# A change to a kernel

A Trainium2 kernel in raw Bass. Each change is traced through the code before it is run; then its result is given, and at the end why.

## The inputs

From the reference program:

~~~python
kernel_name = 'mk_adj_preln_d4_adj_r2_51e902'
~~~

The reference program's inputs, by name, type and shape:

~~~text
x: float32 [32, 256, 256]
adj: int32 [256, 256]
L0_gnn_W: float32 [256, 256]
L0_gnn_a_src: float32 [256]
L0_gnn_a_dst: float32 [256]
L1_gnn_W_heads: float32 [4, 256, 256]
L1_gnn_a_heads: float32 [4, 512]
L1_gnn_W_out: float32 [1024, 256]
L1_gnn_a_out: float32 [512]
L1_gnn_w1: float32 [256, 256]
L1_gnn_b1: float32 [256]
L1_gnn_w2: float32 [256, 256]
L1_gnn_b2: float32 [256]
L1_gnn_ln_gamma: float32 [256]
L1_gnn_ln_beta: float32 [256]
L2_gnn_W: float32 [256, 512]
L2_gnn_b: float32 [256]
L3_gnn_Wq: float32 [256, 256]
L3_gnn_bq: float32 [256]
L3_gnn_Wk: float32 [256, 256]
L3_gnn_bk: float32 [256]
L3_gnn_Wv: float32 [256, 256]
L3_gnn_bv: float32 [256]
L3_gnn_Wo: float32 [256, 256]
L3_gnn_bo: float32 [256]
~~~

## The kernel

This version passes the check below. Parts that the changes do not touch are left out, as marked.

~~~python
from contextlib import ExitStack
import concourse.bass as bass
from concourse import mybir
f32 = mybir.dt.float32
f32r = mybir.dt.float32r
i32 = mybir.dt.int32
ALU = mybir.AluOpType
ACT = mybir.ActivationFunctionType
AX = mybir.AxisListType
P = 128
NB, N, D = 32, 256, 256
T = N // P
K = D // P
# ... lines 14 to 20 stand in the diff
SLOPE = [0.2] + [0.01] * (H1 + 1)
GATS = 2 + H1
ROUNDS = GATS + H3
SCALE = float(DH) ** -0.5
LN0, LN1, LNF, LN2, LN3 = range(5)
NLN = 5
TURN = {LN0: 0, LN1: 1, LN2: 2, LN3: 3}
def slot_steps():
    def norm(n):
        out = [("stats", n), ("coef", n), ("norm", n)]
        return out + ([("turn", n), ("hi", n), ("lo", n)] if n in TURN else [])
    def soften(g):
        return [("dst", g), ("dmax", g), ("leak", g), ("logit", g), ("prob", g)]
# ... lines 34 to 63 left out
def build(nc, x, adj, W0, a0s, a0d, W1, a1, WO1, aO1, w1, b1, w2, b2, gam, bet, W2, b2g,
          Wq, bq, Wk, bk, Wv, bv, Wo, bo, out):
    with ExitStack() as ctx:
# ... lines 67 to 70 left out
        def per_slot(name, shape, dt=f32):
            return [sb(f"{name}{s}", shape, dt) for s in range(SLOTS)]
        def sems(name):
            return [sem(f"{name}{s}") for s in range(SLOTS)]
        ident = sb("ident", [P])
        w0h, w0l = sb("w0h", [K, D + 2], f32r), sb("w0l", [K, D + 2], f32r)
        w1h, w1l = sb("w1h", [K, H1 * D], f32r), sb("w1l", [K, H1 * D], f32r)
        a1h, a1l = sb("a1h", [K, 2 * H1], f32r), sb("a1l", [K, 2 * H1], f32r)
        wout = sb("wout", [H1 * K, D + 2])
        wup, wdown = sb("wup", [K, D]), sb("wdown", [K, D])
        w2h, w2l = sb("w2h", [K, 2 * D], f32r), sb("w2l", [K, 2 * D], f32r)
        wqh, wql = sb("wqh", [K, D], f32r), sb("wql", [K, D], f32r)
        wkh, wkl = sb("wkh", [K, D], f32r), sb("wkl", [K, D], f32r)
        wvh, wvl = sb("wvh", [K, D], f32r), sb("wvl", [K, D], f32r)
        woT = sb("woT", [K, D])
        mask = sb("mask", [T, N])
        adjT = sb("adjT", [T, N], f32r)
        deg = sb("deg", [T])
# ... lines 89 to 91 left out
        gamb, betb, bob = sb("gamb", [D]), sb("betb", [D]), sb("bob", [D])
        bcol = sb("bcol", [4 * K])
# ... lines 94 to 101 stand in the diff
        VE, NM, RS, NMR = (per_slot(n, [T]) for n in ("VE", "NM", "RS", "NMR"))
        VAL = per_slot("VAL", [T, H1 * D])
        SD = per_slot("SD", [T, 2 * H1])
# ... lines 105 to 130 stand in the diff
        set_dve, set_pool, set_pe = sem("set_dve"), sem("set_pool"), sem("set_pe")
        reducing = sem("reducing")
# ... lines 133 to 152 stand in the diff
            return [[(name, s, late, arg) for name, arg in steps] for s in group]
        def walk(eng, handlers):
# ... lines 155 to 159 left out
            with eng.Fori(0, ITERS - 1) as it:
                run(merge(tag(second, GA, 0) + tag(first, GB, 0)), it)
                run(merge(tag(first, GA, 1) + tag(second, GB, 0)), it)
            run(merge(tag(second, GA, 0) + tag(first, GB, 0)), ITERS - 1)
            run(merge(tag(second, GB, 0)), ITERS - 1)
        def wait(eng, s_, it, per_pass, n):
            eng.wait_ge(s_, it * per_pass + n)
        raw = {n: ET[0][:, 2 * j:2 * j + 2, :] for j, n in enumerate(("Wq", "Wk", "Wv", "Wo"))}
# ... lines 168 to 180 stand in the diff
                 (w2h, w2l, slice(0, D)), (w2h, w2l, slice(D, 2 * D)), (woT, None, whole)]
        TURN_SRC = [adjf[:, :, :], raw["Wq"], raw["Wk"], raw["Wv"], raw2[:, :, 0:D], raw2[:, :, D:2 * D], raw["Wo"]]
# ... lines 183 to 186 left out
        with nc.Block() as block:
            @block.sync
            def _(sp):
                def bc(v):
                    return v.partition_broadcast(P)
                g0 = [(adji, adj.rearrange("(t p) n -> p t n", p=P)),
                      (wup[:, :, :], w1.rearrange("(t p) n -> p t n", p=P)),
# ... lines 194 to 203 left out
                g3 = [(degb[:, 0, :], bc(b2g)), (degb[:, 1, :], bc(b2g)), (ffnb[:, :], bc(b2)),
                      (gamb[:, :], bc(gam)), (betb[:, :], bc(bet)), (bob[:, :], bc(bo))]
                g3 += [(brow[2 * j:2 * j + 2, :], v.rearrange("(t p) -> t p", p=P)) for j, v in enumerate((b1, bq, bk, bv))]
                for j, g in enumerate((g0, g1, g2, g3)):
                    for dst, src in g:
                        sp.dma_start(dst, src).then_inc(w_in[j], 16)
                w_counts.extend(16 * len(g) for g in (g0, g1, g2, g3))
                def rows(dram, it, s):
                    return dram[bass.ds(it * SLOTS + s, 1), :, :].rearrange("a (t p) d -> p (a t) d", p=P)
                for s in range(SLOTS):
                    sp.dma_start(X[s][:, :, :], rows(x, 0, s)).then_inc(x_in[s], 16)
                with sp.Fori(0, ITERS - 1) as it:
                    for s in range(SLOTS):
                        wait(sp, xb_up[s], it, 3, 3)
# ... lines 218 to 227 stand in the diff
            def _(pool):
                pool.memset(ident[:, :], 0.0).then_inc(set_pool, 1)
# ... lines 230 to 232 left out
                pool.affine_select(out=ident[:, :], in_=ident[:, :], compare_op=ALU.not_equal, fill=1.0,
                                   base=0, pattern=[[-1, P]], channel_multiplier=1).then_inc(set_pool, 1)
                pool.wait_ge(set_dve, SET_ALL)
                def coef(s, it, n):
                    wait(pool, stats[s], it, NLN, n + 1)
                    pool.tensor_tensor(NM[s][:, :], zero[:, :], MV[s][:, :, 0], ALU.subtract)
                    pool.tensor_scalar(VE[s][:, :], MV[s][:, :, 1], EPS, 1.0, ALU.add, ALU.mult)
                    pool.drain()
# ... lines 241 to 248 stand in the diff
                        add_bias(s, it, 2)
                def add_bias(s, it, j):
                    for t in range(T):
                        b = (betb[:, :], degb[:, t, :], bob[:, :])[j]
# ... lines 253 to 267 stand in the diff
                act.wait_ge(set_dve, SET_ALL)
                def norm(s, it, n):
                    wait(act, coef_up[s], it, NLN, n + 1)
                    f = ACT.Identity if n == LNF else ACT.Relu
                    src = Y if n == LNF else X
                    for t in range(T):
                        ins = act.activation(HN[s][:, t, :], src[s][:, t, :], f, bias=NMR[s][:, t:t + 1],
# ... lines 275 to 344 stand in the diff
            @block.vector
            def _(dve):
                count = [0]
                def mark(ins):
                    count[0] += 1
                    ins.then_inc(set_dve, 1)
                def split(hi, lo, src):
                    mark(dve.tensor_copy(hi, src))
                    dve.wait_ge(set_dve, count[0])
                    mark(dve.tensor_tensor(lo, src, hi.bitcast(f32), ALU.subtract))
                dve.wait_ge(w_in[0], w_counts[0])
                mark(dve.tensor_copy(adjf[:, :, :], adji))
# ... lines 357 to 370 left out
                for t in range(K):
                    for j in range(2):
                        dot(WA[:, t, j:j + 1], raw0[:, t, :], a0b[:, j, :])
                        for h in range(H1):
                            dot(WA1[:, t, j * H1 + h:j * H1 + h + 1], raw1[:, t, h * D:(h + 1) * D], av[:, 2 * h + j, :])
                for t in range(H1 * K):
                    for j in range(2):
                        dot(wout[:, t, D + j:D + j + 1], wout[:, t, 0:D], aOb[:, j, :])
                split(w0h[:, :, 0:D], w0l[:, :, 0:D], raw0)
                split(w0h[:, :, D:D + 2], w0l[:, :, D:D + 2], WA[:, :, :])
# ... lines 381 to 391 stand in the diff
                    elif hi is adjT:
                        mark(dve.tensor_copy(adjT[:, :, :], src))
                    else:
# ... lines 395 to 401 stand in the diff
                    if n == LN0:
                        wait(dve, x_in[s], it, 16, 16)
                    src = Y if n == LNF else X
                    for t in range(T):
                        dve.bn_stats(ST[s][:, t, :], src[s][:, t, :])
                    dve.drain()
                    for t in range(T):
                        ins = dve.bn_aggr(MV[s][:, t, :], ST[s][:, t, :])
# ... lines 410 to 429 stand in the diff
                        wait(dve, prob_up[s], it, ROUNDS, g)
# ... lines 431 to 437 stand in the diff
                    dve.drain()
                    dve.tensor_tensor(U[s][:, :], NDM[s][:, :], SD[s][:, :, h], ALU.subtract)
                    dve.drain()
                    dve.scalar_tensor_tensor(NMX[s][:, :], U[s][:, :], SLOPE[g], U[s][:, :], ALU.mult, ALU.min)
                def logit(s, it, g):
# ... lines 443 to 449 stand in the diff
                    wait(dve, prob_up[s], it, ROUNDS, r + 1)
                    ins = dve.reciprocal(RI[r % 2][s][:, :], SUM[r % 2][s][:, :])
                    if r == 0:
                        dve.drain()
                        ins = dve.tensor_tensor(RI[0][s][:, :], RI[0][s][:, :], linked[:, :], ALU.mult)
                    ins.then_inc(rinv_up[s], 1)
                def x0(s, it, _):
# ... lines 457 to 465 stand in the diff
                    if e:
# ... lines 467 to 520 stand in the diff
                def onorm(s, it, h):
                    r = GATS + h
                    rinv(s, it, r)
# ... lines 524 to 537 stand in the diff
                           "elu": elu, "eT": eT, "ysum": ysum, "x1": x1, "mlo": mlo, "self": own, "x2": x2,
                           "ks": ks, "smax": smax, "onorm": onorm, "done": finish})
            @block.tensor
            def _(pe):
                pe.wait_ge(set_pool, 4)
# ... lines 543 to 549 stand in the diff
                    if n > 2:
                        pe.wait_ge(set_dve, TURN_MARKS[n - 3])
# ... lines 552 to 563 stand in the diff
                def three(bank, stat, mov):
                    ops = [(k, a, b) for k in range(K) for a, b in ((0, 0), (0, 1), (1, 0))]
                    for n, (k, a, b) in enumerate(ops):
                        last = pe.matmul(bank, stat(a, k), mov(b, k), start=(n == 0), stop=(n == len(ops) - 1))
                    return last
                def turn(s, it, n):
# ... lines 570 to 576 stand in the diff
                    return lambda a, k: (HH, HL)[a][s][:, k, t * P:(t + 1) * P]
                def h_all(s):
                    return lambda a, k: (HH, HL)[a][s][:, k, :]
                def proj(s, it, p):
# ... lines 581 to 726 stand in the diff
_INS = ['x', 'adj', 'L0_gnn_W', 'L0_gnn_a_src', 'L0_gnn_a_dst', 'L1_gnn_W_heads', 'L1_gnn_a_heads', 'L1_gnn_W_out',
# ... lines 728 to 745 left out
~~~

## The check

Each version is built for the chip and then run in the instruction-level simulator with its race detector on. The run must end, and the outputs must be finite and agree with the reference within bounds. A version can fail by a data race, a semaphore race, a deadlock, NaN or inf, wrong values, a read of memory that it has not written, or a refusal by the build. The simulator fills memory that was never written with NaN and refuses most reads of bytes that still belong to an earlier tile.

## Change 1, to the kernel above

~~~diff
--- before.py
+++ after.py
@@ -14,7 +14,7 @@
 H1 = 4
 H3 = 8
 DH = D // H3
-SLOTS = 2
+SLOTS = 4
 ITERS = NB // SLOTS
 EPS = 1e-5
 MASKED = -1e30
@@ -94,8 +94,6 @@
         b1c, bqc, bkc, bvc = (bcol[:, K * j:K * j + K] for j in range(4))
         minus_half, zero = sb("minus_half", [T]), sb("zero", [T])
         X = per_slot("X", [T, D])
-        XB = per_slot("XB", [T, D])
-        XO = per_slot("XO", [T, D])
         HN = per_slot("HN", [T, D])
         HH, HL = per_slot("HH", [K, N], f32r), per_slot("HL", [K, N], f32r)
         ST, MV = per_slot("ST", [T, 6]), per_slot("MV", [T, 2])
@@ -105,26 +103,37 @@
         NAS = per_slot("NAS", [T, H1])
         SMX = [per_slot(f"SMX{j}_", [T]) for j in range(2)]
         NDM, U, NMX = per_slot("NDM", [T]), per_slot("U", [T]), per_slot("NMX", [T])
-        LG = [per_slot(f"LG{j}_", [T, N]) for j in range(2)]
+        LG = per_slot("LG", [T, N])
         LK = per_slot("LK", [T, N])
-        PR = [per_slot(f"PR{j}_", [T, N]) for j in range(2)]
+        PR = per_slot("PR", [T, N])
+        PT = per_slot("PT", [T, N])
         SUM = [per_slot(f"SUM{j}_", [T]) for j in range(2)]
         RI = [per_slot(f"RI{j}_", [T]) for j in range(2)]
-        PT = per_slot("PT", [T, N])
-        EX, PO, EL = per_slot("EX", [T, D]), per_slot("PO", [T, D]), per_slot("EL", [T, D])
+        EL = per_slot("EL", [T, D])
         ET = per_slot("ET", [H1 * K, N])
-        OT = per_slot("OT", [K, N])
-        F1 = per_slot("F1", [K, N])
-        Y = per_slot("Y", [T, D])
-        MH, ML = per_slot("MH", [T, D], f32r), per_slot("ML", [T, D], f32r)
+        EX, F1, Y = HN, PT, LK
+        MH, ML = HH, HL
+        XB = EL
+        OT = [v[:, 0:K, :] for v in ET]
+        XO = [v[:, K:2 * K, :] for v in ET]
+        SG = [LG, LK]
         QT = [v[:, :, 0:N] for v in VAL]
         KT = [v[:, :, N:2 * N] for v in VAL]
         VV = [v[:, :, 2 * N:3 * N] for v in VAL]
         O3 = [v[:, :, 3 * N:4 * N] for v in VAL]
         def banks(name):
             return [ctx.enter_context(nc.psum_tensor(f"{name}{s}", [P, 512], f32)) for s in range(SLOTS)]
-        turnb, probb, mm0, mm1 = banks("turnb"), banks("probb"), banks("mm0"), banks("mm1")
-        mmb = [[mm0[s], mm1[s]] for s in range(SLOTS)]
+        bankA, bankB = banks("bankA"), banks("bankB")
+        AB = [[bankA[s], bankB[s]] for s in range(SLOTS)]
+        def s_bank(s, h):
+            return AB[s][1 - h % 2]
+        def t_bank(s, h):
+            return AB[s][1 - h % 2]
+        HN_BANK = {LN0: 0, LN1: 1, LN2: 0, LN3: 1}
+        def dst_bank(s, g):
+            return AB[s][1 if g == 1 else 0]
+        def m_bank(s, h):
+            return AB[s][h % 2]
         def two(ap):
             return ap[:, :].rearrange("p (t n) -> p t n", t=2)
         w_in = [sem(f"w_in{j}") for j in range(4)]
@@ -133,20 +142,18 @@
         x_in, stored = sems("x_in"), sems("stored")
         stats, coef_up, normed = sems("stats"), sems("coef_up"), sems("normed")
         turned, hi_up, lo_up = sems("turned"), sems("hi_up"), sems("lo_up")
-        proj_up, vals_up, sdp_up, sd_up = sems("proj_up"), sems("vals_up"), sems("sdp_up"), sems("sd_up")
-        dst_up, dmax_up, nmx_up, leak_up, logit_up = (sems(n) for n in
-                                                      ("dst_up", "dmax_up", "nmx_up", "leak_up", "logit_up"))
+        dst_up, dmax_up, leak_up, logit_up = (sems(n) for n in ("dst_up", "dmax_up", "leak_up", "logit_up"))
         prob_up, pturned, pvals_up, mixed = sems("prob_up"), sems("pturned"), sems("pvals_up"), sems("mixed")
-        rinv_up = sems("rinv_up")
+        rinv_up, score_up, smax_up, o_up = sems("rinv_up"), sems("score_up"), sems("smax_up"), sems("o_up")
         expo_up, elu_up, eturned, eT_up = sems("expo_up"), sems("elu_up"), sems("eturned"), sems("eT_up")
-        x_up, xb_up = sems("x_up"), sems("xb_up")
-        up_up, relu_up, down_up, gb_up, gain_up = (sems(n) for n in
-                                                   ("up_up", "relu_up", "down_up", "gb_up", "gain_up"))
-        msg_up, mhi_up, mlo_up, self_up, nbr_up = (sems(n) for n in
-                                                   ("msg_up", "mhi_up", "mlo_up", "self_up", "nbr_up"))
-        qkv_up, qs_up, ks_up, vs_up = sems("qkv_up"), sems("qs_up"), sems("ks_up"), sems("vs_up")
-        score_up, smax_up, o_up = sems("score_up"), sems("smax_up"), sems("o_up")
-        oturned, oT_up, wo_up, done = sems("oturned"), sems("oT_up"), sems("wo_up"), sems("done")
+        xb_up, side_up, done = sems("xb_up"), sems("side_up"), sems("done")
+        product = sems("product")
+        moved = sems("moved")
+        taken = sems("taken")
+        PROJ0, PROJ1, PARTS, PROJ5, UP, DOWN, MSG, NBR, Q, KEY, V, WO = 1, 2, 6, 7, 8, 9, 10, 11, 12, 13, 14, 15
+        PRODUCTS = 15
+        M_VAL0, M_VAL1, M_VAL5, M_RELU, M_MSG, M_Q, M_V, M_O, MOVES = 1, 2, 6, 7, 8, 9, 10, 11, 11
+        T_SD0, T_SD1, T_SD5, T_MSG, T_OWN, T_KEY, TAKES = 1, 2, 3, 4, 5, 6, 6
         first, second = slot_steps()
         GA, GB = list(range(SLOTS // 2)), list(range(SLOTS // 2, SLOTS))
         def tag(steps, group, late):
@@ -168,13 +175,13 @@
         raw2 = VAL[0][:, 0:2, 0:2 * D]
         raw0 = VAL[0][:, :, 2 * D:3 * D]
         raw1 = VAL[1][:, :, :]
-        adji = PR[0][0][:, :, :].bitcast(i32)
-        adjf = PR[1][0]
+        adji = PR[0][:, :, :].bitcast(i32)
+        adjf = PR[1]
         av = ET[1]
         junk = LK[0]
         brow = LK[1][:, 0, 0:P]
-        a0b = PO[0]
-        aOb = PO[1]
+        a0b = EL[0]
+        aOb = EL[1]
         WA, WA1 = sb("WA", [K, 2]), sb("WA1", [K, 2 * H1])
         whole = slice(0, D)
         TURNS = [(adjT, None, whole), (wqh, wql, whole), (wkh, wkl, whole), (wvh, wvl, whole),
@@ -218,10 +225,10 @@
                         wait(sp, normed[s], it, NLN, NLN)
                         sp.dma_start(X[s][:, :, :], rows(x, it + 1, s)).then_inc(x_in[s], 16)
                         wait(sp, done[s], it, 1, 1)
-                        sp.dma_start(rows(out, it, s), XO[s][:, :, :]).then_inc(stored[s], 16)
+                        sp.dma_start(rows(out, it, s), XO[s]).then_inc(stored[s], 16)
                 for s in range(SLOTS):
                     wait(sp, done[s], ITERS - 1, 1, 1)
-                    sp.dma_start(rows(out, ITERS - 1, s), XO[s][:, :, :]).then_inc(stored[s], 16)
+                    sp.dma_start(rows(out, ITERS - 1, s), XO[s]).then_inc(stored[s], 16)
                 for s in range(SLOTS):
                     sp.wait_ge(stored[s], 16 * ITERS + 1)
             @block.gpsimd
@@ -241,8 +248,6 @@
                     pool.tensor_tensor(RS[s][:, :], VE[s][:, :], minus_half[:, :], ALU.pow)
                     pool.drain()
                     pool.tensor_tensor(NMR[s][:, :], NM[s][:, :], RS[s][:, :], ALU.mult).then_inc(coef_up[s], 1)
-                    if n == LN1:
-                        add_bias(s, it, 0)
                     if n == LN2:
                         add_bias(s, it, 1)
                     if n == LN3:
@@ -253,15 +258,16 @@
                         ins = pool.tensor_tensor(XB[s][:, t, :], X[s][:, t, :], b, ALU.add)
                     ins.then_inc(xb_up[s], 1)
                 def gb(s, it, _):
-                    wait(pool, eT_up[s], it, H1 + 1, H1 + 1)
+                    wait(pool, eturned[s], it, H1 + 1, H1 + 1)
                     for t in range(T):
                         ins = pool.tensor_tensor(EL[s][:, t, :], EL[s][:, t, :], ffnb[:, :], ALU.add)
-                    ins.then_inc(gb_up[s], 1)
+                    ins.then_inc(side_up[s], 1)
                 def gain(s, it, _):
                     wait(pool, normed[s], it, NLN, LNF + 1)
                     for t in range(T):
                         ins = pool.tensor_tensor(Y[s][:, t, :], HN[s][:, t, :], gamb[:, :], ALU.mult)
-                    ins.then_inc(gain_up[s], 1)
+                    ins.then_inc(side_up[s], 1)
+                    add_bias(s, it, 0)
                 walk(pool, {"coef": coef, "up": gb, "gain": gain})
             @block.scalar
             def _(act):
@@ -275,70 +281,71 @@
                                              scale=RS[s][:, t:t + 1])
                     ins.then_inc(normed[s], 1)
                 def hi(s, it, n):
-                    wait(act, turned[s], it, 4, TURN[n] + 1)
-                    act.activation(HH[s][:, :, :], two(turnb[s]), ACT.Copy).then_inc(hi_up[s], 1)
+                    wait(act, turned[s], it, 5, TURN[n] + 1)
+                    act.activation(HH[s][:, :, :], two(AB[s][HN_BANK[n]]), ACT.Copy).then_inc(hi_up[s], 1)
                 def vals(s, it, p):
-                    wait(act, proj_up[s], it, 6, p + 1)
+                    wait(act, product[s], it, PRODUCTS, PROJ5 if p == 5 else PROJ0 + p)
                     if p in (0, 5):
                         for t in range(T):
-                            ins = act.activation(VAL[s][:, t, 0:D], mmb[s][t][:, 0:D], ACT.Copy)
+                            ins = act.activation(VAL[s][:, t, 0:D], AB[s][t][:, 0:D], ACT.Copy)
                     else:
                         t, c = (p - 1) // 2, (p - 1) % 2
-                        ins = act.activation(VAL[s][:, t, c * 512:(c + 1) * 512], mmb[s][(p - 1) % 2][:, :], ACT.Copy)
-                    ins.then_inc(vals_up[s], 1)
+                        ins = act.activation(VAL[s][:, t, c * 512:(c + 1) * 512], AB[s][(p - 1) % 2][:, :], ACT.Copy)
+                    ins.then_inc(moved[s], 1)
                 def leak(s, it, g):
                     wait(act, dmax_up[s], it, GATS, g + 1)
                     h = g - 1 if 1 <= g <= H1 else 0
                     for t in range(T):
-                        ins = act.activation(LK[s][:, t, :], LG[0][s][:, t, :], ACT.Identity,
+                        ins = act.activation(LK[s][:, t, :], LG[s][:, t, :], ACT.Identity,
                                              bias=NAS[s][:, t, h:h + 1], scale=SLOPE[g])
                     ins.then_inc(leak_up[s], 1)
                 def prob(s, it, g):
                     wait(act, logit_up[s], it, GATS, g + 1)
                     for t in range(T):
-                        ins = act.activation(PR[g % 2][s][:, t, :], LG[0][s][:, t, :], ACT.Exp,
+                        ins = act.activation(PR[s][:, t, :], LG[s][:, t, :], ACT.Exp,
                                              bias=NMX[s][:, t:t + 1], scale=-1.0, accum_out=SUM[g % 2][s][:, t:t + 1])
                     ins.then_inc(prob_up[s], 1)
                 def sprob(s, it, h):
                     wait(act, smax_up[s], it, H3, h + 1)
                     r = GATS + h
                     for t in range(T):
-                        ins = act.activation(PR[r % 2][s][:, t, :], LG[h % 2][s][:, t, :], ACT.Exp,
+                        ins = act.activation(PR[s][:, t, :], SG[h % 2][s][:, t, :], ACT.Exp,
                                              bias=SMX[h % 2][s][:, t:t + 1], scale=-1.0,
                                              accum_out=SUM[r % 2][s][:, t:t + 1])
                     ins.then_inc(prob_up[s], 1)
                 def pvals(s, it, r):
                     wait(act, pturned[s], it, ROUNDS, r + 1)
-                    act.activation(PT[s][:, :, :], two(probb[s]), ACT.Copy).then_inc(pvals_up[s], 1)
+                    bank = bankB[s] if r < GATS else t_bank(s, r - GATS)
+                    act.activation(PT[s][:, :, :], two(bank), ACT.Copy).then_inc(pvals_up[s], 1)
                 def expo(s, it, e):
                     wait(act, rinv_up[s], it, ROUNDS, e + 2)
                     wait(act, mixed[s], it, ROUNDS, e + 2)
                     g = e + 1
                     for t in range(T):
-                        ins = act.activation(EX[s][:, t, :], mmb[s][g % 2][:, t * D:(t + 1) * D], ACT.Exp,
+                        ins = act.activation(EX[s][:, t, :], bankA[s][:, t * D:(t + 1) * D], ACT.Exp,
                                              scale=RI[g % 2][s][:, t:t + 1])
                     ins.then_inc(expo_up[s], 1)
                 def relu(s, it, _):
-                    wait(act, up_up[s], it, 1, 1)
+                    wait(act, product[s], it, PRODUCTS, UP)
                     for t in range(K):
-                        ins = act.activation(F1[s][:, t, :], mm0[s][:, t * N:(t + 1) * N], ACT.Relu, bias=b1c[:, t:t + 1])
-                    ins.then_inc(relu_up[s], 1)
+                        ins = act.activation(F1[s][:, t, :], bankA[s][:, t * N:(t + 1) * N], ACT.Relu, bias=b1c[:, t:t + 1])
+                    ins.then_inc(moved[s], 1)
                 def mhi(s, it, _):
-                    wait(act, msg_up[s], it, 1, 1)
-                    for t in range(T):
-                        ins = act.activation(MH[s][:, t, :], mmb[s][t][:, D:2 * D], ACT.Copy)
-                    ins.then_inc(mhi_up[s], 1)
+                    wait(act, product[s], it, PRODUCTS, MSG)
+                    for t in range(T):
+                        ins = act.activation(MH[s][:, t, :], AB[s][t][:, D:2 * D], ACT.Copy)
+                    ins.then_inc(moved[s], 1)
                 def qs(s, it, _):
-                    wait(act, qkv_up[s], it, 3, 1)
+                    wait(act, product[s], it, PRODUCTS, Q)
                     for t in range(K):
-                        ins = act.activation(QT[s][:, t, :], mm0[s][:, t * N:(t + 1) * N], ACT.Identity, bias=bqc[:, t:t + 1])
-                    ins.then_inc(qs_up[s], 1)
+                        ins = act.activation(QT[s][:, t, :], bankA[s][:, t * N:(t + 1) * N], ACT.Identity, bias=bqc[:, t:t + 1])
+                    ins.then_inc(moved[s], 1)
                 def vs(s, it, _):
-                    wait(act, qkv_up[s], it, 3, 3)
-                    act.activation(VV[s], two(probb[s]), ACT.Copy).then_inc(vs_up[s], 1)
+                    wait(act, product[s], it, PRODUCTS, V)
+                    act.activation(VV[s], two(bankA[s]), ACT.Copy).then_inc(moved[s], 1)
                 def oT(s, it, _):
-                    wait(act, oturned[s], it, 1, 1)
-                    act.activation(OT[s][:, :, :], two(probb[s]), ACT.Copy).then_inc(oT_up[s], 1)
+                    wait(act, turned[s], it, 5, 5)
+                    act.activation(OT[s], two(bankA[s]), ACT.Copy).then_inc(moved[s], 1)
                 walk(act, {"norm": norm, "hi": hi, "vals": vals, "leak": leak, "prob": prob, "sprob": sprob,
                            "pvals": pvals, "spvals": lambda s, it, h: pvals(s, it, GATS + h), "expo": expo,
                            "relu": relu, "mhi": mhi, "qs": qs, "vs": vs, "oT": oT})
@@ -381,11 +388,11 @@
                 split(w1h[:, :, :], w1l[:, :, :], raw1)
                 split(a1h[:, :, :], a1l[:, :, :], WA1[:, :, :])
                 dve.wait_ge(set_pe, 1)
-                mark(dve.tensor_copy(bcol[:, :], probb[0][:, 0:4 * K]))
+                mark(dve.tensor_copy(bcol[:, :], bankB[0][:, 0:4 * K]))
                 n = 0
                 for hi, lo, cols in TURNS:
                     n += 1
-                    src = two(turnb[n % 2])
+                    src = two(bankA[n % 2])
                     dve.wait_ge(set_pe, n + 1)
                     if hi is woT:
                         mark(dve.tensor_copy(woT[:, :, :], src))
@@ -395,7 +402,7 @@
                         split(hi[:, :, cols], lo[:, :, cols], src)
                     turn_marks.append(count[0])
                 dve.wait_ge(set_pe, n + 2)
-                mark(dve.tensor_tensor(bob[:, :], mm0[0][:, 0:D], bob[:, :], ALU.add))
+                mark(dve.tensor_tensor(bob[:, :], bankB[1][:, 0:D], bob[:, :], ALU.add))
                 assert count[0] == SET_ALL, count
                 assert turn_marks == TURN_MARKS, turn_marks
                 def stats_(s, it, n):
@@ -410,20 +417,20 @@
                     ins.then_inc(stats[s], 1)
                 def lo(s, it, n):
                     wait(dve, hi_up[s], it, 4, TURN[n] + 1)
-                    dve.tensor_tensor(HL[s][:, :, :], two(turnb[s]), HH[s][:, :, :].bitcast(f32),
+                    dve.tensor_tensor(HL[s][:, :, :], two(AB[s][HN_BANK[n]]), HH[s][:, :, :].bitcast(f32),
                                       ALU.subtract).then_inc(lo_up[s], 1)
                 def sd(s, it, l):
                     heads = H1 if l == 1 else 1
                     if l == 1:
-                        wait(dve, sdp_up[s], it, 1, 1)
-                        dve.tensor_copy(SD[s][:, :, :], turnb[s][:, 0:4 * H1].rearrange("p (t n) -> p t n", t=T))
+                        wait(dve, product[s], it, PRODUCTS, PARTS)
+                        dve.tensor_copy(SD[s][:, :, :], bankA[s][:, 0:4 * H1].rearrange("p (t n) -> p t n", t=T))
                     else:
-                        wait(dve, vals_up[s], it, 6, 6 if l else 1)
+                        wait(dve, moved[s], it, MOVES, M_VAL5 if l else M_VAL0)
                         for t in range(T):
-                            dve.tensor_copy(SD[s][:, t, 0:2], mmb[s][t][:, D:D + 2])
+                            dve.tensor_copy(SD[s][:, t, 0:2], AB[s][t][:, D:D + 2])
                     dve.drain()
                     dve.tensor_scalar(NAS[s][:, :, 0:heads], SD[s][:, :, 0:heads], -SLOPE[l], None,
-                                      ALU.mult).then_inc(sd_up[s], 1)
+                                      ALU.mult).then_inc(taken[s], 1)
                 def dmax(s, it, g):
                     wait(dve, dst_up[s], it, GATS, g + 1)
                     if g:
@@ -431,7 +438,7 @@
                     h = g - 1 if 1 <= g <= H1 else 0
                     dve.sem_inc(reducing, 1)
                     for t in range(T):
-                        ins = dve.tensor_tensor_reduce(out=LG[0][s][:, t, :], in0=turnb[s][:, 0:N], in1=mask[:, t, :],
+                        ins = dve.tensor_tensor_reduce(out=LG[s][:, t, :], in0=dst_bank(s, g)[:, 0:N], in1=mask[:, t, :],
                                                        scale=-1.0, scalar=3.0e38, op0=ALU.add, op1=ALU.min,
                                                        accum_out=NDM[s][:, t:t + 1])
                     ins.then_inc(dmax_up[s], 1)
@@ -443,7 +450,7 @@
                     wait(dve, leak_up[s], it, GATS, g + 1)
                     h = g - 1 if 1 <= g <= H1 else 0
                     for t in range(T):
-                        ins = dve.scalar_tensor_tensor(LG[0][s][:, t, :], LG[0][s][:, t, :], SD[s][:, t, h:h + 1],
+                        ins = dve.scalar_tensor_tensor(LG[s][:, t, :], LG[s][:, t, :], SD[s][:, t, h:h + 1],
                                                        LK[s][:, t, :], ALU.subtract, ALU.min)
                     ins.then_inc(logit_up[s], 1)
                 def rinv(s, it, r):
@@ -457,9 +464,8 @@
                     dve.drain()
                     wait(dve, mixed[s], it, ROUNDS, 1)
                     for t in range(T):
-                        ins = dve.scalar_tensor_tensor(X[s][:, t, :], mm0[s][:, t * D:(t + 1) * D], RI[0][s][:, t:t + 1],
+                        ins = dve.scalar_tensor_tensor(X[s][:, t, :], bankA[s][:, t * D:(t + 1) * D], RI[0][s][:, t:t + 1],
                                                        X[s][:, t, :], ALU.mult, ALU.add)
-                    ins.then_inc(x_up[s], 1)
                     dve.drain()
                 def elu(s, it, e):
                     g = e + 1
@@ -467,54 +473,56 @@
                         wait(dve, eturned[s], it, H1 + 1, e)
                     wait(dve, expo_up[s], it, H1 + 1, e + 1)
                     for t in range(T):
-                        dve.tensor_scalar(PO[s][:, t, :], mmb[s][g % 2][:, t * D:(t + 1) * D], RI[g % 2][s][:, t:t + 1],
+                        dve.tensor_scalar(EL[s][:, t, :], bankA[s][:, t * D:(t + 1) * D], RI[g % 2][s][:, t:t + 1],
                                           0.0, ALU.mult, ALU.max)
                     dve.drain()
-                    dve.scalar_tensor_tensor(EL[s][:, :, :], EX[s][:, :, :], 1.0, PO[s][:, :, :], ALU.min,
+                    dve.scalar_tensor_tensor(EL[s][:, :, :], EX[s][:, :, :], 1.0, EL[s][:, :, :], ALU.min,
                                              ALU.add).then_inc(elu_up[s], 1)
                 def eT(s, it, e):
+                    if e == 1:
+                        dve.wait_ge(stored[s], it * 16 + 1)
                     wait(dve, eturned[s], it, H1 + 1, e + 1)
-                    dst = OT[s][:, :, :] if e == H1 else ET[s][:, 2 * e:2 * e + 2, :]
-                    dve.tensor_scalar(dst, two(turnb[s]), -1.0, None, ALU.add).then_inc(eT_up[s], 1)
+                    dst = OT[s] if e == H1 else ET[s][:, 2 * e:2 * e + 2, :]
+                    dve.tensor_scalar(dst, two(bankB[s]), -1.0, None, ALU.add).then_inc(eT_up[s], 1)
                 def ysum(s, it, _):
-                    wait(dve, gb_up[s], it, 1, 1)
-                    wait(dve, down_up[s], it, 1, 1)
-                    dve.tensor_tensor(Y[s][:, :, :], two(mm1[s]), EL[s][:, :, :], ALU.add)
+                    wait(dve, side_up[s], it, 2, 1)
+                    wait(dve, product[s], it, PRODUCTS, DOWN)
+                    dve.tensor_tensor(Y[s][:, :, :], two(bankB[s]), EL[s][:, :, :], ALU.add)
                     dve.drain()
                 def x1(s, it, _):
                     wait(dve, xb_up[s], it, 3, 1)
-                    wait(dve, gain_up[s], it, 1, 1)
-                    dve.tensor_tensor(X[s][:, :, :], Y[s][:, :, :], XB[s][:, :, :], ALU.add).then_inc(x_up[s], 1)
+                    wait(dve, side_up[s], it, 2, 2)
+                    dve.tensor_tensor(X[s][:, :, :], Y[s][:, :, :], XB[s][:, :, :], ALU.add)
                     dve.drain()
                 def mlo(s, it, _):
-                    wait(dve, mhi_up[s], it, 1, 1)
-                    for t in range(T):
-                        ins = dve.tensor_tensor(ML[s][:, t, :], mmb[s][t][:, D:2 * D], MH[s][:, t, :].bitcast(f32),
+                    wait(dve, moved[s], it, MOVES, M_MSG)
+                    for t in range(T):
+                        ins = dve.tensor_tensor(ML[s][:, t, :], AB[s][t][:, D:2 * D], MH[s][:, t, :].bitcast(f32),
                                                 ALU.subtract)
-                    ins.then_inc(mlo_up[s], 1)
+                    ins.then_inc(taken[s], 1)
                 def own(s, it, _):
                     wait(dve, xb_up[s], it, 3, 2)
                     for t in range(T):
-                        ins = dve.scalar_tensor_tensor(X[s][:, t, :], mmb[s][t][:, 0:D], deg[:, t:t + 1],
+                        ins = dve.scalar_tensor_tensor(X[s][:, t, :], AB[s][t][:, 0:D], deg[:, t:t + 1],
                                                        XB[s][:, t, :], ALU.mult, ALU.add)
-                    ins.then_inc(self_up[s], 1)
+                    ins.then_inc(taken[s], 1)
                     dve.drain()
                 def x2(s, it, _):
-                    wait(dve, nbr_up[s], it, 1, 1)
-                    dve.tensor_tensor(X[s][:, :, :], two(probb[s]), X[s][:, :, :], ALU.add).then_inc(x_up[s], 1)
+                    wait(dve, product[s], it, PRODUCTS, NBR)
+                    dve.tensor_tensor(X[s][:, :, :], two(bankA[s]), X[s][:, :, :], ALU.add)
                     dve.drain()
                 def ks(s, it, _):
-                    wait(dve, qkv_up[s], it, 3, 2)
+                    wait(dve, product[s], it, PRODUCTS, KEY)
                     for t in range(K):
-                        ins = dve.tensor_scalar(KT[s][:, t, :], mm1[s][:, t * N:(t + 1) * N], bkc[:, t:t + 1], None, ALU.add)
-                    ins.then_inc(ks_up[s], 1)
+                        ins = dve.tensor_scalar(KT[s][:, t, :], bankB[s][:, t * N:(t + 1) * N], bkc[:, t:t + 1], None, ALU.add)
+                    ins.then_inc(taken[s], 1)
                 def smax(s, it, h):
                     wait(dve, score_up[s], it, H3, h + 1)
                     if h >= 2:
                         wait(dve, prob_up[s], it, ROUNDS, GATS + h - 1)
                     dve.sem_inc(reducing, 1)
                     for t in range(T):
-                        ins = dve.tensor_tensor_reduce(out=LG[h % 2][s][:, t, :], in0=mmb[s][h % 2][:, t * N:(t + 1) * N],
+                        ins = dve.tensor_tensor_reduce(out=SG[h % 2][s][:, t, :], in0=s_bank(s, h)[:, t * N:(t + 1) * N],
                                                        in1=mask[:, t, :], scale=-SCALE, scalar=3.0e38, op0=ALU.add,
                                                        op1=ALU.min, accum_out=SMX[h % 2][s][:, t:t + 1])
                     ins.then_inc(smax_up[s], 1)
@@ -524,14 +532,13 @@
                     dve.drain()
                     wait(dve, mixed[s], it, ROUNDS, r + 1)
                     for t in range(T):
-                        ins = dve.tensor_scalar(O3[s][:, t, h * DH:(h + 1) * DH], turnb[s][:, t * DH:(t + 1) * DH],
+                        ins = dve.tensor_scalar(O3[s][:, t, h * DH:(h + 1) * DH], m_bank(s, h)[:, t * DH:(t + 1) * DH],
                                                 RI[r % 2][s][:, t:t + 1], None, ALU.mult)
                     ins.then_inc(o_up[s], 1)
                 def finish(s, it, _):
                     wait(dve, xb_up[s], it, 3, 3)
-                    dve.wait_ge(stored[s], it * 16 + 1)
-                    wait(dve, wo_up[s], it, 1, 1)
-                    dve.tensor_tensor(XO[s][:, :, :], two(mm0[s]), XB[s][:, :, :], ALU.add).then_inc(done[s], 1)
+                    wait(dve, product[s], it, PRODUCTS, WO)
+                    dve.tensor_tensor(XO[s], two(bankB[s]), XB[s][:, :, :], ALU.add).then_inc(done[s], 1)
                 for s in range(SLOTS):
                     dve.sem_inc(stored[s], 1)
                 walk(dve, {"stats": stats_, "lo": lo, "sd": sd, "dmax": dmax, "logit": logit, "pvals": rinv, "x0": x0,
@@ -543,7 +550,7 @@
                 pe.wait_ge(w_in[2], w_counts[2])
                 pe.wait_ge(set_dve, 1)
                 pe.wait_ge(w_in[3], w_counts[3])
-                pe.transpose(probb[0][:, 0:4 * K], brow[0:4 * K, :], ident[0:4 * K, 0:4 * K]).then_inc(set_pe, 1)
+                pe.transpose(bankB[0][:, 0:4 * K], brow[0:4 * K, :], ident[0:4 * K, 0:4 * K]).then_inc(set_pe, 1)
                 n = 0
                 for hi, lo, cols in TURNS:
                     n += 1
@@ -552,12 +559,12 @@
                     for k in range(K):
                         for t in range(2):
                             src = TURN_SRC[n - 1][:, t, k * P:(k + 1) * P]
-                            last = pe.transpose(turnb[n % 2][:, k * 256 + t * P:k * 256 + (t + 1) * P], src, ident[:, :])
+                            last = pe.transpose(bankA[n % 2][:, k * 256 + t * P:k * 256 + (t + 1) * P], src, ident[:, :])
                     last.then_inc(set_pe, 1)
                 pe.wait_ge(set_dve, SET_ALL - 1)
                 pe.wait_ge(w_in[3], w_counts[3])
                 for k in range(K):
-                    last = pe.matmul(mm0[0][:, 0:D], bvc[:, k:k + 1].to_broadcast([P, P]), woT[:, k, :],
+                    last = pe.matmul(bankB[1][:, 0:D], bvc[:, k:k + 1].to_broadcast([P, P]), woT[:, k, :],
                                      start=(k == 0), stop=(k == K - 1))
                 last.then_inc(set_pe, 1)
                 pe.wait_ge(set_dve, SET_ALL)
@@ -570,7 +577,7 @@
                     wait(pe, normed[s], it, NLN, n + 1)
                     for k in range(K):
                         for t in range(T):
-                            last = pe.transpose(turnb[s][:, k * N + t * P:k * N + (t + 1) * P],
+                            last = pe.transpose(AB[s][HN_BANK[n]][:, k * N + t * P:k * N + (t + 1) * P],
                                                 HN[s][:, t, k * P:(k + 1) * P], ident[:, :])
                     last.then_inc(turned[s], 1)
                 def h_tile(s, t):
@@ -581,146 +588,150 @@
                     if p == 0:
                         wait(pe, lo_up[s], it, 4, 1)
                         for t in range(T):
-                            last = three(mmb[s][t][:, 0:D + 2], h_tile(s, t), lambda b, k: (w0h, w0l)[b][:, k, :])
+                            last = three(AB[s][t][:, 0:D + 2], h_tile(s, t), lambda b, k: (w0h, w0l)[b][:, k, :])
                     elif p == 5:
                         wait(pe, eT_up[s], it, H1 + 1, H1)
                         for t in range(T):
                             for k in range(H1 * K):
-                                last = pe.matmul(mmb[s][t][:, 0:D + 2], ET[s][:, k, t * P:(t + 1) * P], wout[:, k, :],
+                                last = pe.matmul(AB[s][t][:, 0:D + 2], ET[s][:, k, t * P:(t + 1) * P], wout[:, k, :],
                                                  start=(k == 0), stop=(k == H1 * K - 1))
                     else:
                         if p == 1:
                             wait(pe, lo_up[s], it, 4, 2)
                         if p > 2:
-                            wait(pe, vals_up[s], it, 6, p - 1)
+                            wait(pe, moved[s], it, MOVES, M_VAL1 + p - 3)
                         t, c = (p - 1) // 2, (p - 1) % 2
-                        last = three(mmb[s][(p - 1) % 2][:, :], h_tile(s, t),
+                        last = three(AB[s][(p - 1) % 2][:, :], h_tile(s, t),
                                      lambda b, k: (w1h, w1l)[b][:, k, c * 512:(c + 1) * 512])
-                    last.then_inc(proj_up[s], 1)
+                    last.then_inc(product[s], 1)
                 def sdp(s, it, _):
-                    for t in range(T):
-                        last = three(turnb[s][:, t * 2 * H1:(t + 1) * 2 * H1], h_tile(s, t),
+                    wait(pe, moved[s], it, MOVES, M_VAL1 + 2)
+                    for t in range(T):
+                        last = three(bankA[s][:, t * 2 * H1:(t + 1) * 2 * H1], h_tile(s, t),
                                      lambda b, k: (a1h, a1l)[b][:, k, :])
-                    last.then_inc(sdp_up[s], 1)
+                    last.then_inc(product[s], 1)
                 def dst(s, it, g):
-                    wait(pe, sd_up[s], it, 3, 1 if g == 0 else 3 if g == 5 else 2)
-                    if 2 <= g <= H1:
-                        wait(pe, dmax_up[s], it, GATS, g)
+                    wait(pe, taken[s], it, TAKES, T_SD0 if g == 0 else T_SD5 if g == 5 else T_SD1)
+                    if g == 1:
+                        wait(pe, moved[s], it, MOVES, M_VAL1 + 3)
                     if 3 <= g <= H1:
-                        wait(pe, eT_up[s], it, H1 + 1, g - 2)
+                        wait(pe, elu_up[s], it, H1 + 1, g - 2)
                     c = H1 + g - 1 if 1 <= g <= H1 else 1
                     for t in range(T):
-                        last = pe.transpose(turnb[s][:, t * P:(t + 1) * P], SD[s][:, t, c:c + 1].to_broadcast([P, P]),
+                        last = pe.transpose(dst_bank(s, g)[:, t * P:(t + 1) * P], SD[s][:, t, c:c + 1].to_broadcast([P, P]),
                                             ident[:, :])
                     last.then_inc(dst_up[s], 1)
                 def pturn(s, it, r):
                     wait(pe, prob_up[s], it, ROUNDS, r + 1)
-                    if r:
-                        wait(pe, pvals_up[s], it, ROUNDS, r)
+                    bank = bankB[s] if r < GATS else t_bank(s, r - GATS)
+                    if 2 <= r <= H1:
+                        wait(pe, eT_up[s], it, H1 + 1, r - 1)
+                    if r > GATS:
+                        wait(pe, o_up[s], it, H3, r - GATS)
                     for j in range(T):
                         for t in range(T):
-                            last = pe.transpose(probb[s][:, j * N + t * P:j * N + (t + 1) * P],
-                                                PR[r % 2][s][:, t, j * P:(j + 1) * P], ident[:, :])
+                            last = pe.transpose(bank[:, j * N + t * P:j * N + (t + 1) * P],
+                                                PR[s][:, t, j * P:(j + 1) * P], ident[:, :])
                     last.then_inc(pturned[s], 1)
                 def mix(s, it, g):
                     wait(pe, pvals_up[s], it, ROUNDS, g + 1)
-                    if g >= 3 and g <= H1:
-                        wait(pe, elu_up[s], it, H1 + 1, g - 2)
+                    if 1 <= g < H1:
+                        wait(pe, dmax_up[s], it, GATS, g + 2)
+                    if g == H1:
+                        wait(pe, elu_up[s], it, H1 + 1, g - 1)
                     h = g - 1 if 1 <= g <= H1 else 0
                     for t in range(T):
                         for j in range(T):
-                            last = pe.matmul(mmb[s][g % 2][:, t * D:(t + 1) * D], PT[s][:, j, t * P:(t + 1) * P],
+                            last = pe.matmul(bankA[s][:, t * D:(t + 1) * D], PT[s][:, j, t * P:(t + 1) * P],
                                              VAL[s][:, j, h * D:(h + 1) * D], start=(j == 0), stop=(j == T - 1))
                     last.then_inc(mixed[s], 1)
                 def eturn(s, it, e):
                     wait(pe, elu_up[s], it, H1 + 1, e + 1)
-                    if e + 2 <= H1:
-                        wait(pe, dmax_up[s], it, GATS, e + 3)
                     for k in range(K):
                         for t in range(T):
-                            last = pe.transpose(turnb[s][:, k * N + t * P:k * N + (t + 1) * P],
+                            last = pe.transpose(bankB[s][:, k * N + t * P:k * N + (t + 1) * P],
                                                 EL[s][:, t, k * P:(k + 1) * P], ident[:, :])
                     last.then_inc(eturned[s], 1)
                 def up(s, it, _):
                     wait(pe, eT_up[s], it, H1 + 1, H1 + 1)
                     for t in range(K):
                         for k in range(K):
-                            last = pe.matmul(mm0[s][:, t * N:(t + 1) * N], wup[:, k, t * P:(t + 1) * P], OT[s][:, k, :],
+                            last = pe.matmul(bankA[s][:, t * N:(t + 1) * N], wup[:, k, t * P:(t + 1) * P], OT[s][:, k, :],
                                              start=(k == 0), stop=(k == K - 1))
-                    last.then_inc(up_up[s], 1)
+                    last.then_inc(product[s], 1)
                 def down(s, it, _):
-                    wait(pe, relu_up[s], it, 1, 1)
+                    wait(pe, moved[s], it, MOVES, M_RELU)
                     for t in range(T):
                         for k in range(K):
-                            last = pe.matmul(mm1[s][:, t * D:(t + 1) * D], F1[s][:, k, t * P:(t + 1) * P], wdown[:, k, :],
+                            last = pe.matmul(bankB[s][:, t * D:(t + 1) * D], F1[s][:, k, t * P:(t + 1) * P], wdown[:, k, :],
                                              start=(k == 0), stop=(k == K - 1))
-                    last.then_inc(down_up[s], 1)
+                    last.then_inc(product[s], 1)
                 def msg(s, it, _):
                     wait(pe, lo_up[s], it, 4, 3)
                     for t in range(T):
-                        last = three(mmb[s][t][:, :], h_tile(s, t), lambda b, k: (w2h, w2l)[b][:, k, :])
-                    last.then_inc(msg_up[s], 1)
+                        last = three(AB[s][t][:, :], h_tile(s, t), lambda b, k: (w2h, w2l)[b][:, k, :])
+                    last.then_inc(product[s], 1)
                 def nbr(s, it, _):
-                    wait(pe, mlo_up[s], it, 1, 1)
+                    wait(pe, taken[s], it, TAKES, T_OWN)
                     for t in range(T):
                         ops = [(j, m) for j in range(T) for m in (MH, ML)]
                         for n, (j, m) in enumerate(ops):
-                            last = pe.matmul(probb[s][:, t * D:(t + 1) * D], adjT[:, j, t * P:(t + 1) * P], m[s][:, j, :],
+                            last = pe.matmul(bankA[s][:, t * D:(t + 1) * D], adjT[:, j, t * P:(t + 1) * P], m[s][:, j, :],
                                              start=(n == 0), stop=(n == len(ops) - 1))
-                    last.then_inc(nbr_up[s], 1)
+                    last.then_inc(product[s], 1)
                 def q(s, it, _):
                     wait(pe, lo_up[s], it, 4, 4)
                     for t in range(K):
-                        last = three(mm0[s][:, t * N:(t + 1) * N],
+                        last = three(bankA[s][:, t * N:(t + 1) * N],
                                      lambda a, k: (wqh, wql)[a][:, k, t * P:(t + 1) * P], h_all(s))
-                    last.then_inc(qkv_up[s], 1)
+                    last.then_inc(product[s], 1)
                 def k_(s, it, _):
                     for t in range(K):
-                        last = three(mm1[s][:, t * N:(t + 1) * N],
+                        last = three(bankB[s][:, t * N:(t + 1) * N],
                                      lambda a, k: (wkh, wkl)[a][:, k, t * P:(t + 1) * P], h_all(s))
-                    last.then_inc(qkv_up[s], 1)
+                    last.then_inc(product[s], 1)
                 def v(s, it, _):
-                    for t in range(T):
-                        last = three(probb[s][:, t * D:(t + 1) * D], h_tile(s, t), lambda b, k: (wvh, wvl)[b][:, k, :])
-                    last.then_inc(qkv_up[s], 1)
+                    wait(pe, moved[s], it, MOVES, M_Q)
+                    for t in range(T):
+                        last = three(bankA[s][:, t * D:(t + 1) * D], h_tile(s, t), lambda b, k: (wvh, wvl)[b][:, k, :])
+                    last.then_inc(product[s], 1)
                 def score(s, it, h):
-                    if h < 2:
-                        wait(pe, qs_up[s], it, 1, 1)
-                        wait(pe, ks_up[s], it, 1, 1)
+                    if h == 0:
+                        wait(pe, taken[s], it, TAKES, T_KEY)
+                    elif h == 1:
+                        wait(pe, moved[s], it, MOVES, M_V)
                     else:
-                        wait(pe, smax_up[s], it, H3, h - 1)
+                        wait(pe, pvals_up[s], it, ROUNDS, GATS + h - 1)
                     o, r = (h * DH) // P, (h * DH) % P
                     for t in range(T):
-                        last = pe.matmul(mmb[s][h % 2][:, t * N:(t + 1) * N], QT[s][r:r + DH, o, t * P:(t + 1) * P],
+                        last = pe.matmul(s_bank(s, h)[:, t * N:(t + 1) * N], QT[s][r:r + DH, o, t * P:(t + 1) * P],
                                          KT[s][r:r + DH, o, :], start=True, stop=True)
                     last.then_inc(score_up[s], 1)
                 def spturn(s, it, h):
-                    if h == 0:
-                        wait(pe, vs_up[s], it, 1, 1)
                     pturn(s, it, GATS + h)
                 def smix(s, it, h):
                     wait(pe, pvals_up[s], it, ROUNDS, GATS + h + 1)
-                    if h:
-                        wait(pe, o_up[s], it, H3, h)
+                    if h + 1 < H3:
+                        wait(pe, smax_up[s], it, H3, h + 2)
                     for t in range(T):
                         for j in range(T):
-                            last = pe.matmul(turnb[s][:, t * DH:(t + 1) * DH], PT[s][:, j, t * P:(t + 1) * P],
+                            last = pe.matmul(m_bank(s, h)[:, t * DH:(t + 1) * DH], PT[s][:, j, t * P:(t + 1) * P],
                                              VV[s][:, j, h * DH:(h + 1) * DH], start=(j == 0), stop=(j == T - 1))
                     last.then_inc(mixed[s], 1)
                 def oturn(s, it, _):
                     wait(pe, o_up[s], it, H3, H3)
                     for k in range(K):
                         for t in range(T):
-                            last = pe.transpose(probb[s][:, k * N + t * P:k * N + (t + 1) * P],
+                            last = pe.transpose(bankA[s][:, k * N + t * P:k * N + (t + 1) * P],
                                                 O3[s][:, t, k * P:(k + 1) * P], ident[:, :])
-                    last.then_inc(oturned[s], 1)
+                    last.then_inc(turned[s], 1)
                 def wo(s, it, _):
-                    wait(pe, oT_up[s], it, 1, 1)
+                    wait(pe, moved[s], it, MOVES, M_O)
                     for t in range(T):
                         for k in range(K):
-                            last = pe.matmul(mm0[s][:, t * D:(t + 1) * D], OT[s][:, k, t * P:(t + 1) * P], woT[:, k, :],
+                            last = pe.matmul(bankB[s][:, t * D:(t + 1) * D], OT[s][:, k, t * P:(t + 1) * P], woT[:, k, :],
                                              start=(k == 0), stop=(k == K - 1))
-                    last.then_inc(wo_up[s], 1)
+                    last.then_inc(product[s], 1)
                 walk(pe, {"turn": turn, "proj": proj, "sdp": sdp, "dst": dst, "pturn": pturn, "mix": mix,
                           "eturn": eturn, "up": up, "down": down, "msg": msg, "nbr": nbr, "q": q, "k": k_, "v": v,
                           "score": score, "spturn": spturn, "smix": smix, "oturn": oturn, "wo": wo})
~~~

### Trace

1. Hunks in order.
- `SLOTS` 2→4, so `ITERS` = 8.
- `XB`, `XO`, `OT`, `F1`, `Y`, `MH`, `ML`, `EX` become aliases. `PO` goes. `LG` and `PR` become single.
- PSUM becomes `bankA`, `bankB` per slot, with `s_bank`, `t_bank`, `dst_bank`, `m_bank`.
- Many semaphores merge into `product`, `moved`, `taken`, `side_up`; `turned` now counts 5.
- Setup aliases move to `PR[0]`, `PR[1]`, `EL[0]`, `EL[1]`, and setup banks are renamed.
- SP: `XO` slices. Pool: `add_bias(…,0)` moves into `gain`; `gb` waits `eturned`.
- ACT, DVE, PE: new banks, new counts, and a `stored` wait moved from `finish` to `eT`.

2. Space. PSUM is 2×4 = 8 banks of 2 KiB, exactly full. SBUF per slot: X, HN, HH, HL 8192; VAL 8192; LG, LK, PR, PT 8192; EL 2048; ET 8192; sum 34816. Small tiles: thirteen of 8 bytes = 104, ST 48, MV 16, SD 64, NAS 32, giving 264. Four slots: 140320. Shared printed: ident 512, w0 4128, w1 16384, a1 128, wout 8256, wup/wdown 4096, w2 8192, q/k/v 12288, woT/mask/adjT 6144, gamb/betb/bob 3072, plus about 140 small. Sum 63340. Lines 89 to 91 are left out; `degb` and `ffnb` by use are 2048 and 1024. Total about 206732 bytes against about 208 KiB. It fits on what is visible; padding 17 small tiles per slot to 32 bytes adds roughly 1.5 KiB, still inside.

3. Semaphores: 30 per-slot names ×4 = 120, plus `w_in` 4, three setup and `reducing`, 128. The Trainium skill gives 256 per core.

4. Counts. `product`: proj 0..4 give 1..5, sdp 6, proj 5 7, up 8, down 9, msg 10, nbr 11, q 12, k 13, v 14, wo 15. `moved`: vals 1..6, relu 7, mhi 8, qs 9, vs 10, oT 11. `taken`: sd 1..3, mlo 4, own 5, ks 6. `side_up`: gb 1, gain 2. Each has one incrementing engine. `turned` has four norms and `oturn` as fifth; `hi` uses 5 per pass. All agree.

5. First part of a pass. `turn` LN0 uses A; its old content was read by `oT`, and `wo` waited `M_O`. `proj` 0 writes A and B after `lo`; B's previous reader `finish` is earlier on DVE than that `lo`. `dst` 0 (A) waits T_SD0, pturn 0 uses B, and mix 0 overwrites A after the chain dmax→prob→pvals. LN1 uses B, after x0. proj 3 waits moved 2 (vals 1) and proj 4 waits 3 (vals 2). sdp (A) waits 4 (vals 3), and dst 1 (B) waits 5 (vals 4). No bank is rewritten before its reader.

6. Heads, bank A. dst(2) waits taken 2, so sdp's values are read. mix(1) waits `dmax_up` 3, dmax(2). dst(3) waits elu_up 1, elu(0), which read mix(1). mix(2) waits dmax(3). dst(4) waits elu(1), mix(3) waits dmax(4), mix(4) waits elu_up 3, elu(2). Closed for A.

7. Heads, bank B. pturn(1) follows dmax(1) through prob. eturn(0) follows pvals(1), because mix(1) waited it. pturn(2) waits eT_up 1, pturn(4) waits eT_up 3. proj 5 waits eT_up 4; pturn(5) follows dst(5), which waits T_SD5. Does `eturn` lose protection with its dmax wait removed? Only dst(1) uses B, and it was read long before.

8. Can those waits deadlock? mix(g) needs dst(g+1) earlier on PE, and pturn(g) needs eturn(g-2) earlier. The order is in lines 34 to 63, left out. The old waits show dmax(g+1) before eturn(g-1) and eT(g-2) before dst(g+1), compatible with both. No printed line shows a cycle.

9. Is single `PR` safe? prob(g+1) must follow pturn(g). It is safe if ACT runs pvals(g) before prob(g+1), since pvals waits `pturned`. Neither prob nor sprob has a direct wait for it, and the ACT order is unseen. The same holds for sprob(h+1): smax(h+1) alone does not order spturn(h). This stays open.

10. Attention banks. score 0 (B) waits T_KEY; score 1 (A) waits M_V. v waited M_Q, so QT is ready. For even h, A carries score(h+1), read by smax(h+1); smix(h) waits smax_up h+2; onorm(h); spturn(h+1) waits o_up h+1; spvals(h+1); score(h+3) waits pvals_up GATS+h+2, that same spvals. At h=7 smix uses B, whose spturn(6) values were read by spvals(6). oturn (A) waits o_up 8; A held spturn(7), read. wo (B) waits M_O after onorm(7). SG[h%2] is rewritten in smax(h) only after sprob(h-2).

11. FFN and messages. up (A) follows eT(4), which follows elu(4). down (B) follows the same eT. LN2 in A follows relu. msg follows lo_up 3, later than ysum on DVE. nbr (A) waits T_OWN, after mlo and own. LN3 in B is past both readers. q (A) comes after x2.

12. Aliases. EX=HN: turn LN1 has finished before expo, and norm LNF comes after elu(4) through ysum and stats. F1=PT: relu waits UP, issued after mix 5. PE matmuls complete in program order by the Trainium skill's TensorE page. MH/ML overwrite HH/HL only after MSG. Y=LK: logit(5) and ysum are both DVE, with elu's drain between them; gain writes after `normed`; smax(1) comes after x1. OT is ET rows 0:2: eT(4) waits eturned 5, after proj 5 on PE.

13. EL/XB. elu e≥1 waits eturned e before the first write, and the in-place second operation follows a drain. gb waits eturned 5, so the last transpose has read EL; ysum waits side_up 1. add_bias 0 follows LNF, hence ysum; X already holds x0's result, and x1 waits xb_up 1. Bias increments keep order 1, 2, 3. In the next pass elu(0) follows `finish` on DVE, with the drains of stats, sd and dmax between them.

14. XO is ET rows 2:4. Is a store still reading when the next pass writes? eT(1) waits stored ≥ 16·it+1: 1, 17, …, 113. eT(0) touches rows 0:2 only. SP issues the store after `done` and waits on nothing DVE is holding back. `finish` writes after proj 5 read those rows.

15. Setup. Setup banks A[0], A[1], B[0], B[1] are distinct and TURN_MARKS still guards reuse. New names have the old shapes, and engines wait SET_ALL. DVE reads one PSUM operand per operation; Pool touches SBUF only.

16. Weighing. No certain fault was found; banks, counts and aliases close in the printed lines. The riskiest new access is the single `PR`, guarded by `pvals` waiting `pturned` only if ACT's order has it ahead of the next `prob`. After that come the new PE waits against the unseen order, and SBUF with about 6 KB left. The forecast is a pass, with a data race on `PR` as the main alternative.

Verdict before the run: it passes the check (chance of passing: 79 in 100).

### Result

The version passed the check.

## Why change 1 passed

A near version failed with a data race:

~~~text
RaceCondition: Single-core race (core 0)
WRITE(ET1) without proper synchronization with prior op READ(ET1) that updates stored1 to 17, but this WRITE only waited on stored1 >= 0. The prior op is SDMA packets on HWDGE queue of SP (qSPDynamicHW) engines 0,1,2,3,4,5,6,7,8,9,10,11,12,13,14,15 (#43 on engine 0).
Prior Instruction I-140 :  SP DMACopy out=[dt.float32@out_dram_set:R[SP_tmp_138][[256, 128], [32768, 2], [1, 256]], R64[SP_bcreg1_lo:SP_bcreg1_hi]] in=[dt.float32@ET1_set+512:[[2048, 128], [256, 2], [1, 256]], R64[SP_bcreg1_lo:SP_bcreg1_hi]] queue=qSPDynamicHW mode=Copy oob_is_err=True cce_op=AluOpType.bypass single_packet=False ant_dge_precooked=True  update:S[stored1]+=16
[cut]
~~~

From that version to this one:

~~~diff
--- before.py
+++ after.py
@@ -480,4 +480,6 @@
                                              ALU.add).then_inc(elu_up[s], 1)
                 def eT(s, it, e):
+                    if e == 1:
+                        dve.wait_ge(stored[s], it * 16 + 1)
                     wait(dve, eturned[s], it, H1 + 1, e + 1)
                     dst = OT[s] if e == H1 else ET[s][:, 2 * e:2 * e + 2, :]
@@ -536,5 +538,4 @@
                 def finish(s, it, _):
                     wait(dve, xb_up[s], it, 3, 3)
-                    dve.wait_ge(stored[s], it * 16 + 1)
                     wait(dve, product[s], it, PRODUCTS, WO)
                     dve.tensor_tensor(XO[s], two(bankB[s]), XB[s][:, :, :], ALU.add).then_inc(done[s], 1)
~~~

`XO = [v[:, K:2 * K, :] for v in ET]` puts the output tile in rows 2:4 of `ET`, which SP's store DMA reads after `done`. The next pass first rewrites those rows in `eT` with `e == 1`, through `ET[s][:, 2 * e:2 * e + 2, :]`, well before `finish`. The line that keeps this right is `dve.wait_ge(stored[s], it * 16 + 1)` at `e == 1`. The seed increment and one store of 16 make `stored` 17 before the rewrite at `it` = 1. `finish` comes later on the same queue, so it needs no wait of its own.

The near version kept that wait in `finish`. Its message reports WRITE(ET1) against I-140, a DMA reading `ET1_set+512`. 512 elements are two rows of 256, so this is `XO` of slot 1. The store brings `stored1` to 17, while the write had waited only for `stored1 >= 0`. The message does not print the writing instruction; it is likely `eT` at `e == 1`.

The deciding rule comes from the message: an engine's write must be ordered after a DMA's read of the same bytes, here through the semaphore which that DMA updates. The Trainium skill's DMA page agrees that only the full 16 shows a finished transfer. For a store on SP's queue, a wait must therefore precede an engine's first write of any alias, not only the write under the old name.

The trace in hindsight. The forecast was right. Step 14 decided it: store read, rows 2:4, `eT(1)`, and waits 1, 17, …, 113 for `it` 0 to 7, which recount correctly. 

Other recounts hold: 30×4+8 = 128 semaphores, 140320+63340+3072 = 206732 bytes, and the bank chains of steps 5 to 7 and 10.

Step 16 named single `PR` as riskiest, but the near version broke at `ET`. Steps 8 and 9 left PE order and `PR` open because lines 34 to 63 are not printed. The result settles them for the simulator: no deadlock and no race on `PR`. Step 2 used inferred sizes for left-out tiles; the build found space. Nothing here was run on a chip.

To carry over. When a DMA's source tile becomes an alias of a working buffer, find the first write in the next pass to those bytes under any name, and check that the wait for the DMA's completion stands before it.
